# A change to a kernel

A Trainium2 kernel in Tile for eight cores. Each change is traced through the code before it is run; then its result is given, and at the end why.

## The inputs

From the reference program:

~~~python
kernel_name = 'mk_adj_resnorm_d4_adj_128_a78b43'
~~~

The reference program's inputs, by name, type and shape, before any split over the cores:

~~~text
x: bfloat16 [32, 512, 128]
adj: bfloat16 [512, 512]
L0_gnn_q: bfloat16 [128, 128]
L0_gnn_k: bfloat16 [128, 128]
L0_gnn_v: bfloat16 [128, 128]
L1_gnn_Wi: bfloat16 [128, 128]
L1_gnn_bi: bfloat16 [128]
L1_gnn_We: bfloat16 [256, 1]
L1_gnn_be: bfloat16 [1]
L1_gnn_Wn: bfloat16 [256, 128]
L1_gnn_bn: bfloat16 [128]
L1_gnn_Wm: bfloat16 [256, 128]
L1_gnn_bm: bfloat16 [128]
L2_gnn_weight: bfloat16 [3, 1, 128, 128]
L2_gnn_bias: bfloat16 [1, 1, 128]
L3_gnn_w3_w: bfloat16 [128, 256]
L3_gnn_w3_b: bfloat16 [128]
L3_gnn_u3_w: bfloat16 [128, 128]
L3_gnn_u3_b: bfloat16 [128]
L3_gnn_w4_w: bfloat16 [128, 256]
L3_gnn_w4_b: bfloat16 [128]
L3_gnn_w5_w: bfloat16 [128, 256]
L3_gnn_w5_b: bfloat16 [128]
L3_gnn_u5_w: bfloat16 [128, 128]
L3_gnn_u5_b: bfloat16 [128]
~~~

## The kernel

This version passes the check below.

~~~python
import math
from concourse import mybir
from concourse.libnrt import PhysicalAddress, get_dma_mask_from_physical, logical_to_physical_core_id
from concourse.masks import make_identity
ALU = mybir.AluOpType
ACT = mybir.ActivationFunctionType
F32 = mybir.dt.float32
F16 = mybir.dt.float16
BF16 = mybir.dt.bfloat16
NB = 4
P = 128
C = 4
N = 512
EPS = 1e-5
OFFSET = (0, 6, 9, 12)
def input_shard_spec():
    return {"x": (("core_a", "core_b", "hbm"), None, None)}
def kernel(tc, ins, outs):
    nc = tc.nc
    out = outs[0]
    import contextlib
    with contextlib.ExitStack() as ctx:
        const = ctx.enter_context(tc.sbuf_pool(name="const", bufs=1))
        keep = ctx.enter_context(tc.sbuf_pool(name="keep", bufs=1))
        work = ctx.enter_context(tc.sbuf_pool(name="work", bufs=1))
        psum = ctx.enter_context(tc.psum_pool(name="psum", bufs=1))
        def psB(dtype=F32, b=3):
            return psum.tile([P, 512], dtype, name=f"psB{b}", tag=f"B{b}", bufs=2)
        idb = const.tile([P, P], BF16, name="idb")
        make_identity(nc, idb[:])
        idh = const.tile([P, P], F16, name="idh")
        nc.gpsimd.tensor_copy(idh[:], idb[:])
        ones = const.tile([P, P], F16, name="ones")
        nc.vector.memset(ones[:], 1.0)
        half = const.tile([P, P], F16, name="half")
        nc.vector.memset(half[:], 0.5)
        neghalf = const.tile([P, 4], F32, name="neghalf")
        nc.vector.memset(neghalf[:], -0.5)
        sel = const.tile([P, P], BF16, name="sel")
        nc.gpsimd.memset(sel[:], 0.0)
        nc.gpsimd.memset(sel[0:1], 1.0)
        def load(name, src, shape, eng):
            t = const.tile(shape, BF16, name=name)
            eng.dma_start(out=t[:], in_=src)
            return t
        def load_x(b, eng):
            t = keep.tile([P, C, P], BF16, name=f"xb{b}")
            eng.dma_start(out=t[:], in_=ins["x"][b].rearrange("(p c) d -> p c d", c=C))
            return t
        xb = [None] * NB
        q_s = load("q_s", ins["L0_gnn_q"][:, :], [P, P], nc.sync)
        k_s = load("k_s", ins["L0_gnn_k"][:, :], [P, P], nc.scalar)
        xb[0] = load_x(0, nc.sync)
        xb[1] = load_x(1, nc.scalar)
        v_s = load("v_s", ins["L0_gnn_v"][:, :], [P, P], nc.scalar)
        adjb = load("adjb", ins["adj"][:, :].rearrange("(p c) m -> p c m", c=C), [P, C, N], nc.sync)
        bias_b = const.tile([P, 8], BF16, name="bias_b")
        cols = ["L1_gnn_bi", "L1_gnn_bn", "L3_gnn_w3_b", "L3_gnn_u3_b", "L3_gnn_w4_b", "L3_gnn_w5_b", "L3_gnn_u5_b"]
        def load_col(i):
            nc.gpsimd.dma_start(out=bias_b[:, i : i + 1], in_=ins[cols[i]][:].unsqueeze(1))
        Wi = load("Wi", ins["L1_gnn_Wi"][:, :], [P, P], nc.sync)
        for i in range(7):
            load_col(i)
        nc.gpsimd.dma_start(out=bias_b[:, 7:8], in_=ins["L1_gnn_be"][:].partition_broadcast(P))
        We = load("We", ins["L1_gnn_We"][:, :].rearrange("(t p) o -> p (t o)", p=P), [P, 2], nc.sync)
        Wn = load("Wn", ins["L1_gnn_Wn"][:, :].rearrange("(t p) o -> p t o", p=P), [P, 2, P], nc.sync)
        Wm = load("Wm", ins["L1_gnn_Wm"][:, :].rearrange("(t p) o -> p t o", p=P), [P, 2, P], nc.sync)
        bm = const.tile([P, P], BF16, name="bm")
        nc.sync.dma_start(out=bm[:], in_=ins["L1_gnn_bm"][:].partition_broadcast(P))
        xb[2] = load_x(2, nc.sync)
        xb[3] = load_x(3, nc.sync)
        W2 = load("W2", ins["L2_gnn_weight"][:, :, :, :].rearrange("k a c d -> c (k a) d"), [P, 3, P], nc.sync)
        b2 = const.tile([P, P], BF16, name="b2")
        nc.sync.dma_start(
            out=b2[:], in_=ins["L2_gnn_bias"][:, :, :].rearrange("a b d -> (a b d)").partition_broadcast(P)
        )
        w3 = load("w3", ins["L3_gnn_w3_w"][:, :], [P, 256], nc.sync)
        w4 = load("w4", ins["L3_gnn_w4_w"][:, :], [P, 256], nc.sync)
        w5 = load("w5", ins["L3_gnn_w5_w"][:, :], [P, 256], nc.sync)
        u3 = load("u3", ins["L3_gnn_u3_w"][:, :], [P, P], nc.sync)
        u5 = load("u5", ins["L3_gnn_u5_w"][:, :], [P, P], nc.sync)
        def transpose_to(dst, src, ident, dt):
            ps = psB(dt)
            nc.tensor.transpose(ps[:, 0:P], src, ident)
            nc.vector.tensor_copy(dst, ps[:, 0:P])
        qT = const.tile([P, P], BF16, name="qT")
        kT = const.tile([P, P], BF16, name="kT")
        M = const.tile([P, P], F16, name="M")
        adjT = const.tile([P, C, N], BF16, name="adjT")
        hm = const.tile([P, C, N], F16, name="hm")
        We_rep = const.tile([P, P], BF16, name="We_rep")
        bf = const.tile([P, 8], F32, name="bf")
        be = bf[:, 7:8]
        b1 = const.tile([P, 2], F32, name="b1")
        nb = const.tile([P, 2], F32, name="nb")
        bm1 = const.tile([P, P], F32, name="bm1")
        deg = const.tile([P, C], F32, name="deg")
        dv = const.tile([P, C], F32, name="dv")
        dg = const.tile([P, C, P], F16, name="dg")
        AhT = const.tile([P, C, N], F16, name="AhT")
        WA = const.tile([P, P], F16, name="WA")
        WB = const.tile([P, P], F16, name="WB")
        WC = const.tile([P, P], F16, name="WC")
        tw = const.tile([P, P], F32, name="tw")
        tw2 = const.tile([P, P], F32, name="tw2")
        nidb = const.tile([P, P], BF16, name="nidb")
        G3 = const.tile([P, 3, P], F16, name="G3")
        u3T = const.tile([P, P], BF16, name="u3T")
        u5T = const.tile([P, P], BF16, name="u5T")
        b_zr = const.tile([P, 4], F32, name="b_zr")
        def prep_qk():
            transpose_to(qT[:], q_s[:], idb[:], BF16)
            transpose_to(kT[:], k_s[:], idb[:], BF16)
            ps = psB()
            nc.tensor.matmul(ps[:, 0:P], lhsT=qT[:], rhs=kT[:], start=True, stop=True)
            nc.vector.tensor_scalar(M[:], ps[:, 0:P], 1.0 / (8.0 * math.sqrt(128.0)), None, ALU.mult)
        def prep_adj(m):
            ps = psB(BF16)
            for c in range(C):
                nc.tensor.transpose(ps[:, c * P : (c + 1) * P], adjb[:, c, m::4], idb[:])
            nc.vector.tensor_copy(adjT[:, m, :], ps[:])
        def prep_rest():
            nc.gpsimd.tensor_copy(We_rep[:], We[:, 1:2].to_broadcast([P, P]))
            nc.gpsimd.tensor_copy(bf[:], bias_b[:])
            nc.gpsimd.tensor_scalar(b1[:], bf[:, 0:2], 1.0, None, ALU.add)
            nc.gpsimd.tensor_scalar(nb[:], bf[:, 0:2], -1.0, None, ALU.mult)
            nc.gpsimd.tensor_tensor(b_zr[:, 0:1], bf[:, 2:3], bf[:, 3:4], ALU.add)
            nc.gpsimd.tensor_tensor(b_zr[:, 1:2], bf[:, 4:5], bf[:, 3:4], ALU.add)
            nc.gpsimd.tensor_tensor(b_zr[:, 2:3], bf[:, 5:6], bf[:, 6:7], ALU.add)
            yield
            nc.vector.tensor_scalar(hm[:], adjT[:], 0.0, 0.005, ALU.is_equal, ALU.mult)
            nc.vector.tensor_add(hm[:], hm[:], adjT[:])
            yield
            ps = psB()
            nc.tensor.matmul(ps[:, 0:P], lhsT=ones[:], rhs=Wm[:, 0], start=True, stop=True)
            nc.vector.tensor_sub(bm1[:], bm[:], ps[:, 0:P])
            yield
            ps = psB()
            for c in range(C):
                for m in range(C):
                    nc.tensor.matmul(
                        ps[:, c : c + 1], lhsT=adjT[:, m, c * P : (c + 1) * P], rhs=ones[:, 0:1],
                        start=m == 0, stop=m == C - 1,
                    )
            nc.vector.tensor_copy(deg[:], ps[:, 0:C])
            nc.gpsimd.tensor_tensor(dv[:], deg[:], neghalf[:], ALU.pow)
            yield
            for c in range(C):
                nc.vector.tensor_scalar(dg[:, c], idh[:], dv[:, c : c + 1], None, ALU.mult)
            for m in range(C):
                ps = psB()
                for c in range(C):
                    nc.tensor.matmul(
                        ps[:, c * P : (c + 1) * P], lhsT=adjb[:, c, m::4], rhs=dg[:, c], start=True, stop=True
                    )
                nc.scalar.activation(AhT[:, m], ps[:], ACT.Copy, scale=dv[:, m : m + 1])
                yield
            nc.gpsimd.tensor_tensor(tw[:], W2[:, 0], W2[:, 1], ALU.add)
            nc.gpsimd.tensor_tensor(WA[:], tw[:], W2[:, 2], ALU.add)
            nc.gpsimd.tensor_scalar(tw2[:], W2[:, 2], -4.0, None, ALU.mult)
            nc.gpsimd.tensor_tensor(WB[:], tw2[:], W2[:, 1], ALU.subtract)
            nc.gpsimd.tensor_scalar(WC[:], W2[:, 2], 2.0, None, ALU.mult)
            yield
            nc.gpsimd.tensor_scalar(nidb[:], idb[:], -1.0, None, ALU.mult)
            for i, terms in enumerate((((w3, idb), (w4, nidb)), ((w4, idb),), ((w5, idb),))):
                ps = psB()
                parts = [(w[:, h * P : (h + 1) * P], ident) for w, ident in terms for h in range(2)]
                for j, (w, ident) in enumerate(parts):
                    nc.tensor.matmul(ps[:, 0:P], lhsT=w, rhs=ident[:], start=j == 0, stop=j == len(parts) - 1)
                nc.vector.tensor_copy(G3[:, i], ps[:, 0:P])
                yield
            transpose_to(u3T[:], u3[:], idb[:], BF16)
            transpose_to(u5T[:], u5[:], idb[:], BF16)
            yield
        def ck(t, c):
            return t[:, c * P : (c + 1) * P]
        def copy_a(dst, src):
            nc.scalar.activation(dst, src, ACT.Copy)
        def layer_norm(b, s, dst):
            st = work.tile([P, C, 3], F32, name=f"st{b}")
            for h in range(2):
                nc.vector.bn_stats(
                    st[:, 2 * h : 2 * h + 2].rearrange("p j k -> p (j k)"),
                    s[:, 2 * h : 2 * h + 2].rearrange("p j d -> p d j"),
                )
            yield
            ve = work.tile([P, C], F32, name=f"ve{b}")
            rs = work.tile([P, C], F32, name=f"rs{b}")
            nc.gpsimd.tensor_scalar(ve[:], st[:, :, 2], 1.0 / P, EPS, ALU.mult, ALU.add)
            nc.gpsimd.tensor_tensor(rs[:], ve[:], neghalf[:], ALU.pow)
            yield
            for c in (3, 0, 1, 2):
                eng = nc.gpsimd if c == 3 else nc.vector
                eng.tensor_scalar(dst[:, c], s[:, c], st[:, c, 1:2], rs[:, c : c + 1], ALU.subtract, ALU.mult)
            yield
        def to_feature(b, dst, src, ident=None, dt=F16):
            ps = psB(dt, b)
            for c in range(C):
                nc.tensor.transpose(ck(ps, c), src[:, c], (ident or idh)[:])
            nc.vector.tensor_copy(dst[:], ps[:])
        def elu_plus_1(b, dst, ps, neg_bias, bias_plus_1):
            u = work.tile([P, N], F16, name=f"elu_u{b}", tag=f"d{b}")
            nc.scalar.activation(u[:], ps[:], ACT.Relu, bias=neg_bias, scale=-1.0)
            e = work.tile([P, N], F16, name=f"elu_e{b}", tag=f"b{b}")
            nc.scalar.activation(e[:], u[:], ACT.Exp, scale=-1.0)
            nc.vector.scalar_tensor_tensor(dst[:], ps[:], bias_plus_1, e[:], ALU.add, ALU.max)
        def weighted(b, pairs, src):
            halves = []
            for h in range(2):
                ps = psB(F32, b).rearrange("p (c f) -> p c f", c=2)
                for j in range(2):
                    for m in range(C):
                        nc.tensor.matmul(
                            ps[:, j, 0:129], lhsT=ck(pairs[:, m], 2 * h + j), rhs=src[:, m], start=m == 0, stop=m == C - 1
                        )
                halves.append(ps)
            return halves
        fin = keep.tile([P, NB, C, P], BF16, name="fin")
        def batch(b):
            xT = work.tile([P, N], BF16, name=f"xT{b}", tag=f"a{b}")
            to_feature(b, xT, xb[b], idb, BF16)
            if b == 0:
                prep_qk()
            yield
            YT = work.tile([P, N], F16, name=f"YT{b}", tag=f"b{b}")
            ps = psB(F32, b)
            nc.tensor.matmul(ps[:], lhsT=M[:], rhs=xT[:], start=True, stop=True)
            copy_a(YT[:], ps[:])
            yield
            th = work.tile([P, C, N], F16, name=f"th{b}", tag=f"T{b}")
            E = work.tile([P, C, N], F16, name=f"E{b}")
            for m in range(C):
                ps = psB(F32, b)
                nc.tensor.matmul(ps[:], lhsT=ck(xT, m), rhs=YT[:], start=True, stop=True)
                nc.scalar.activation(th[:, m], ps[:], ACT.Tanh)
                if b == 0:
                    prep_adj(m)
                if m % 2:
                    nc.scalar.activation(E[:, m - 1 : m + 1], th[:, m - 1 : m + 1], ACT.Exp, scale=8.0)
                    nc.vector.tensor_mul(E[:, m - 1 : m + 1], E[:, m - 1 : m + 1], adjT[:, m - 1 : m + 1])
                    yield
            xv = work.tile([P, C, 129], F16, name=f"xv{b}", tag=f"p{b}")
            nc.gpsimd.memset(xv[:, :, 128:129], 1.0)
            ps = psB(F32, b)
            for c in range(C):
                nc.tensor.matmul(ck(ps, c), lhsT=ck(xT, c), rhs=v_s[:], start=True, stop=True)
            copy_a(xv[:, :, 0:P], ps[:].rearrange("p (c d) -> p c d", c=C))
            yield
            halves = weighted(b, E, xv)
            rec = work.tile([P, C], F32, name=f"rec{b}")
            s = work.tile([P, C, P], F32, name=f"s{b}")
            for h, ps in enumerate(halves):
                nc.vector.reciprocal(rec[:, 2 * h : 2 * h + 2], ps[:, :, 128])
                for j in range(2):
                    c = 2 * h + j
                    nc.vector.scalar_tensor_tensor(
                        s[:, c], ps[:, j, 0:P], rec[:, c : c + 1], xb[b][:, c], ALU.mult, ALU.add
                    )
            yield
            x1 = work.tile([P, C, P], F16, name=f"x1_{b}")
            yield from layer_norm(b, s, x1)
            x1T = work.tile([P, N], F16, name=f"x1T{b}", tag=f"a{b}")
            to_feature(b, x1T, x1)
            x1b = work.tile([P, C, P], F32, name=f"x1b{b}")
            nc.gpsimd.tensor_tensor(x1b[:], x1[:], bm1[:].unsqueeze(1).to_broadcast([P, C, P]), ALU.add)
            yield
            xhT = work.tile([P, N], F16, name=f"xhT{b}", tag=f"c{b}")
            ps = psB(F32, b)
            nc.tensor.matmul(ps[:], lhsT=Wi[:], rhs=x1T[:], start=True, stop=True)
            elu_plus_1(b, xhT, ps, nb[:, 0:1], b1[:, 0:1])
            nc.vector.tensor_scalar(xhT[:], xhT[:], -1.0, None, ALU.add)
            yield
            ps = psB(F32, b)
            for c in range(C):
                nc.tensor.matmul(ps[:, c : c + 1], lhsT=ck(xhT, c), rhs=We[:, 0:1], start=True, stop=True)
            asb = work.tile([P, C], F32, name=f"asb{b}")
            nc.vector.tensor_scalar(asb[:], ps[:, 0:C], be, 0.5, ALU.add, ALU.mult)
            pt = psB(F32, b)
            nc.tensor.matmul(pt[:], lhsT=We_rep[:], rhs=xhT[:], start=True, stop=True)
            e = work.tile([P, C, N], F16, name=f"e{b}", tag=f"T{b}")
            for c in range(C):
                nc.scalar.activation(e[:, c], pt[:], ACT.Tanh, bias=asb[:, c : c + 1], scale=0.5)
            yield
            P1 = work.tile([P, C, P], F16, name=f"P1{b}", tag=f"p{b}")
            ps = psB(F32, b)
            for c in range(C):
                nc.tensor.matmul(ck(ps, c), lhsT=ck(xhT, c), rhs=Wn[:, 0], start=True, stop=True)
            nc.scalar.activation(P1[:], ps[:].rearrange("p (c d) -> p c d", c=C), ACT.Copy, scale=0.5)
            yield
            pr = psB(F32, b)
            pa = psB(F32, b)
            for h in range(2):
                eh = e[:, 2 * h : 2 * h + 2]
                nc.vector.tensor_scalar(eh, eh, 1.0, None, ALU.add)
                nc.vector.tensor_mul(eh, eh, hm[:, 2 * h : 2 * h + 2])
                for m in (2 * h, 2 * h + 1):
                    nc.tensor.matmul(pr[:], lhsT=half[:], rhs=e[:, m], start=m == 0, stop=m == C - 1)
                    nc.tensor.matmul(pa[:], lhsT=P1[:, m], rhs=e[:, m], start=m == 0, stop=False)
                yield
            xs = work.tile([P, N], F16, name=f"xs{b}", tag=f"d{b}")
            nc.vector.tensor_mul(xs[:], pr[:], xhT[:])
            nc.tensor.matmul(pa[:], lhsT=Wn[:, 1], rhs=xs[:], start=False, stop=True)
            yield
            rT = work.tile([P, N], F16, name=f"rT{b}", tag=f"a{b}")
            elu_plus_1(b, rT, pa, nb[:, 1:2], b1[:, 1:2])
            yield
            ps = psB(F32, b)
            for c in range(C):
                nc.tensor.matmul(ck(ps, c), lhsT=ck(rT, c), rhs=Wm[:, 0], start=True, stop=False)
                nc.tensor.matmul(ck(ps, c), lhsT=ck(xhT, c), rhs=Wm[:, 1], start=False, stop=True)
            s = work.tile([P, C, P], F32, name=f"s{b}")
            nc.vector.tensor_add(s[:], ps[:].rearrange("p (c d) -> p c d", c=C), x1b[:])
            yield
            x2 = work.tile([P, C, P], F16, name=f"x2_{b}")
            yield from layer_norm(b, s, x2)
            x2T = work.tile([P, N], F16, name=f"x2T{b}", tag=f"c{b}")
            to_feature(b, x2T, x2)
            yield
            U = work.tile([P, C, P], F16, name=f"U{b}", tag=f"b{b}")
            ps = psB(F32, b)
            for c in range(C):
                nc.tensor.matmul(ck(ps, c), lhsT=ck(x2T, c), rhs=WC[:], start=True, stop=True)
            copy_a(U[:], ps[:].rearrange("p (c d) -> p c d", c=C))
            yield
            def propagate(src, W, biased):
                ps = psB(F32, b)
                for c in range(C):
                    if biased:
                        nc.tensor.matmul(ck(ps, c), lhsT=sel[:], rhs=b2[:], start=True, stop=False)
                    nc.tensor.matmul(
                        ck(ps, c), lhsT=ck(x2T, c), rhs=W[:], start=not biased, stop=False
                    )
                    for m in range(C):
                        nc.tensor.matmul(
                            ck(ps, c), lhsT=ck(AhT[:, m], c), rhs=src[:, m], start=False, stop=m == C - 1,
                        )
                return ps[:].rearrange("p (c d) -> p c d", c=C)
            V = work.tile([P, C, P], F16, name=f"V{b}", tag=f"d{b}")
            copy_a(V[:], propagate(U, WB, False))
            yield
            s = work.tile([P, C, P], F32, name=f"s{b}")
            nc.vector.scalar_tensor_tensor(s[:], propagate(V, WA, True), 0.0, x2[:], ALU.max, ALU.add)
            yield
            x3 = work.tile([P, C, P], F16, name=f"x3_{b}")
            yield from layer_norm(b, s, x3)
            hT = work.tile([P, N], F16, name=f"hT{b}")
            to_feature(b, hT, x3)
            yield
            htok = x3
            for step in range(5):
                ps = psB(F32, b)
                for m in range(C):
                    nc.tensor.matmul(ps[:], lhsT=htok[:, m], rhs=adjT[:, m], start=m == 0, stop=m == C - 1)
                mT = work.tile([P, N], F16, name=f"mT{b}", tag=f"a{b}")
                copy_a(mT[:], ps[:])
                yield
                pg = psB(F32, b)
                nc.tensor.matmul(pg[:], lhsT=u3T[:], rhs=hT[:], start=True, stop=False)
                nc.tensor.matmul(pg[:], lhsT=G3[:, 1], rhs=mT[:], start=False, stop=True)
                r = work.tile([P, N], F16, name=f"r{b}", tag=f"c{b}")
                nc.scalar.activation(r[:], pg[:], ACT.Sigmoid, bias=b_zr[:, 1:2])
                yield
                rh = work.tile([P, N], F16, name=f"rh{b}", tag=f"d{b}")
                nc.vector.tensor_mul(rh[:], r[:], hT[:])
                ps = psB(F32, b)
                nc.tensor.matmul(ps[:], lhsT=G3[:, 2], rhs=mT[:], start=True, stop=False)
                nc.tensor.matmul(ps[:], lhsT=u5T[:], rhs=rh[:], start=False, stop=True)
                yield
                nc.tensor.matmul(pg[:], lhsT=G3[:, 0], rhs=mT[:], start=False, stop=True, skip_group_check=True)
                z = work.tile([P, N], F16, name=f"z{b}", tag=f"b{b}")
                nc.scalar.activation(z[:], pg[:], ACT.Sigmoid, bias=b_zr[:, 0:1])
                hv = work.tile([P, N], F16, name=f"hv{b}")
                nc.scalar.activation(hv[:], ps[:], ACT.Tanh, bias=b_zr[:, 2:3])
                nc.vector.tensor_sub(hv[:], hv[:], hT[:])
                nc.vector.tensor_mul(hv[:], hv[:], z[:])
                nc.vector.tensor_add(hT[:], hT[:], hv[:])
                yield
                ps = psB(F16, b)
                for c in range(C):
                    nc.tensor.transpose(ck(ps, c), ck(hT, c), idh[:])
                p3 = ps[:].rearrange("p (c d) -> p c d", c=C)
                if step < 4:
                    htok = work.tile([P, C, P], F16, name=f"htok{b}")
                    nc.vector.tensor_copy(htok[:], p3)
                    yield
            s = work.tile([P, C, P], F32, name=f"s{b}")
            nc.vector.tensor_add(s[:], p3, x3[:])
            yield from layer_norm(b, s, fin[:, b])
        every = keep.tile([P, 8, NB, C * P], BF16, name="every")
        with tc.collective(replica_groups=[list(range(8))], shared_outs=[every[:]], sems=NB) as cc:
            def gather(b):
                outv = out[:, :, :].rearrange("(r b) (p c) d -> b p r (c d)", b=NB, c=C)[b]
                finv = fin[:, b].rearrange("p c d -> p (c d)")
                for arm in tc.SwitchCoreId([mybir.EngineType.Pool, mybir.EngineType.SP], n=256):
                    rank = arm.logical % 8
                    chip = arm.logical - rank
                    dst = logical_to_physical_core_id(chip, arm.node_id_4)
                    if rank:
                        pa = PhysicalAddress.from_phys(dst, node_id=arm.node_id_4)
                        cc.remote_dma(
                            every[:, rank, b], finv, remote_sem=cc.sems[b], pid=pa.pnc, routing_id=pa.rid,
                            dma_engine_mask=get_dma_mask_from_physical(int(arm) % 128, dst),
                        )
                    else:
                        nc.sync.dma_start(out=outv[:, 0], in_=finv)
                        if b == first_gather:
                            cc.wait_entry_barrier(synchronizes=[every[:]])
                        total = 0
                        for r in range(1, 8):
                            src = logical_to_physical_core_id(chip + r, arm.node_id_4)
                            total += get_dma_mask_from_physical(src, dst).bit_count()
                        cc.wait_inc(cc.sems[b], total, acquire=[every[:, 1:8, b]])
                        nc.sync.dma_start(out=outv[:, 1:8], in_=every[:, 1:8, b])
            first_gather = 0
            live = [batch(b) for b in range(NB)]
            prep = prep_rest()
            age = [0] * NB
            rnd = 0
            while any(live):
                for b in range(NB):
                    if live[b] is None or rnd < OFFSET[b]:
                        continue
                    try:
                        next(live[b])
                    except StopIteration:
                        live[b] = None
                        gather(b)
                if rnd in (4, 5, 6) or rnd >= 9:
                    next(prep, None)
                rnd += 1
~~~

## The check

Each version is built for the chip and then run in the instruction-level simulator with its race detector on. The run must end, and the outputs must be finite and agree with the reference within bounds. A version can fail by a data race, a semaphore race, a deadlock, NaN or inf, wrong values, a read of memory that it has not written, or a refusal by the build. The simulator fills memory that was never written with NaN and refuses most reads of bytes that still belong to an earlier tile. Tile gives a tile its slot at its first write; tiles of one tag take their slots in the order in which the code first writes them, while other ready work may be reordered; a deadlock over slots is found when the kernel is built.

## Change 1, to the kernel above

~~~diff
--- before.py
+++ after.py
@@ -12,7 +12,7 @@
 C = 4
 N = 512
 EPS = 1e-5
-OFFSET = (0, 6, 9, 12)
+ORDER = "@@ORDER@@"
 def input_shard_spec():
     return {"x": (("core_a", "core_b", "hbm"), None, None)}
 def kernel(tc, ins, outs):
@@ -54,6 +54,8 @@
         xb[1] = load_x(1, nc.scalar)
         v_s = load("v_s", ins["L0_gnn_v"][:, :], [P, P], nc.scalar)
         adjb = load("adjb", ins["adj"][:, :].rearrange("(p c) m -> p c m", c=C), [P, C, N], nc.sync)
+        xb[2] = load_x(2, nc.sync)
+        xb[3] = load_x(3, nc.sync)
         bias_b = const.tile([P, 8], BF16, name="bias_b")
         cols = ["L1_gnn_bi", "L1_gnn_bn", "L3_gnn_w3_b", "L3_gnn_u3_b", "L3_gnn_w4_b", "L3_gnn_w5_b", "L3_gnn_u5_b"]
         def load_col(i):
@@ -67,8 +69,6 @@
         Wm = load("Wm", ins["L1_gnn_Wm"][:, :].rearrange("(t p) o -> p t o", p=P), [P, 2, P], nc.sync)
         bm = const.tile([P, P], BF16, name="bm")
         nc.sync.dma_start(out=bm[:], in_=ins["L1_gnn_bm"][:].partition_broadcast(P))
-        xb[2] = load_x(2, nc.sync)
-        xb[3] = load_x(3, nc.sync)
         W2 = load("W2", ins["L2_gnn_weight"][:, :, :, :].rearrange("k a c d -> c (k a) d"), [P, 3, P], nc.sync)
         b2 = const.tile([P, P], BF16, name="b2")
         nc.sync.dma_start(
@@ -79,10 +79,12 @@
         w5 = load("w5", ins["L3_gnn_w5_w"][:, :], [P, 256], nc.sync)
         u3 = load("u3", ins["L3_gnn_u3_w"][:, :], [P, P], nc.sync)
         u5 = load("u5", ins["L3_gnn_u5_w"][:, :], [P, P], nc.sync)
-        def transpose_to(dst, src, ident, dt):
-            ps = psB(dt)
-            nc.tensor.transpose(ps[:, 0:P], src, ident)
+        def transpose_to(dst, src):
+            ps = psB(BF16)
+            nc.tensor.transpose(ps[:, 0:P], src, idb[:])
+            yield
             nc.vector.tensor_copy(dst, ps[:, 0:P])
+            yield
         qT = const.tile([P, P], BF16, name="qT")
         kT = const.tile([P, P], BF16, name="kT")
         M = const.tile([P, P], F16, name="M")
@@ -108,17 +110,13 @@
         u3T = const.tile([P, P], BF16, name="u3T")
         u5T = const.tile([P, P], BF16, name="u5T")
         b_zr = const.tile([P, 4], F32, name="b_zr")
-        def prep_qk():
-            transpose_to(qT[:], q_s[:], idb[:], BF16)
-            transpose_to(kT[:], k_s[:], idb[:], BF16)
-            ps = psB()
-            nc.tensor.matmul(ps[:, 0:P], lhsT=qT[:], rhs=kT[:], start=True, stop=True)
-            nc.vector.tensor_scalar(M[:], ps[:, 0:P], 1.0 / (8.0 * math.sqrt(128.0)), None, ALU.mult)
         def prep_adj(m):
             ps = psB(BF16)
             for c in range(C):
                 nc.tensor.transpose(ps[:, c * P : (c + 1) * P], adjb[:, c, m::4], idb[:])
+            yield
             nc.vector.tensor_copy(adjT[:, m, :], ps[:])
+            yield
         def prep_rest():
             nc.gpsimd.tensor_copy(We_rep[:], We[:, 1:2].to_broadcast([P, P]))
             nc.gpsimd.tensor_copy(bf[:], bias_b[:])
@@ -127,14 +125,19 @@
             nc.gpsimd.tensor_tensor(b_zr[:, 0:1], bf[:, 2:3], bf[:, 3:4], ALU.add)
             nc.gpsimd.tensor_tensor(b_zr[:, 1:2], bf[:, 4:5], bf[:, 3:4], ALU.add)
             nc.gpsimd.tensor_tensor(b_zr[:, 2:3], bf[:, 5:6], bf[:, 6:7], ALU.add)
-            yield
-            nc.vector.tensor_scalar(hm[:], adjT[:], 0.0, 0.005, ALU.is_equal, ALU.mult)
-            nc.vector.tensor_add(hm[:], hm[:], adjT[:])
+            nc.gpsimd.tensor_scalar(nidb[:], idb[:], -1.0, None, ALU.mult)
             yield
             ps = psB()
             nc.tensor.matmul(ps[:, 0:P], lhsT=ones[:], rhs=Wm[:, 0], start=True, stop=True)
+            yield
             nc.vector.tensor_sub(bm1[:], bm[:], ps[:, 0:P])
             yield
+            for h in range(2):
+                two = slice(2 * h, 2 * h + 2)
+                nc.vector.tensor_scalar(hm[:, two], adjT[:, two], 0.0, 0.005, ALU.is_equal, ALU.mult)
+                yield
+                nc.vector.tensor_add(hm[:, two], hm[:, two], adjT[:, two])
+                yield
             ps = psB()
             for c in range(C):
                 for m in range(C):
@@ -142,188 +145,225 @@
                         ps[:, c : c + 1], lhsT=adjT[:, m, c * P : (c + 1) * P], rhs=ones[:, 0:1],
                         start=m == 0, stop=m == C - 1,
                     )
+            yield
             nc.vector.tensor_copy(deg[:], ps[:, 0:C])
+            yield
             nc.gpsimd.tensor_tensor(dv[:], deg[:], neghalf[:], ALU.pow)
             yield
+            nc.gpsimd.tensor_scalar(WC[:], W2[:, 2], 2.0, None, ALU.mult)
+            yield
+            nc.gpsimd.tensor_scalar(tw2[:], W2[:, 2], -4.0, None, ALU.mult)
+            nc.gpsimd.tensor_tensor(WB[:], tw2[:], W2[:, 1], ALU.subtract)
+            yield
+            nc.gpsimd.tensor_tensor(tw[:], W2[:, 0], W2[:, 1], ALU.add)
+            nc.gpsimd.tensor_tensor(WA[:], tw[:], W2[:, 2], ALU.add)
+            yield
             for c in range(C):
                 nc.vector.tensor_scalar(dg[:, c], idh[:], dv[:, c : c + 1], None, ALU.mult)
+            yield
             for m in range(C):
                 ps = psB()
                 for c in range(C):
                     nc.tensor.matmul(
                         ps[:, c * P : (c + 1) * P], lhsT=adjb[:, c, m::4], rhs=dg[:, c], start=True, stop=True
                     )
-                nc.scalar.activation(AhT[:, m], ps[:], ACT.Copy, scale=dv[:, m : m + 1])
-                yield
-            nc.gpsimd.tensor_tensor(tw[:], W2[:, 0], W2[:, 1], ALU.add)
-            nc.gpsimd.tensor_tensor(WA[:], tw[:], W2[:, 2], ALU.add)
-            nc.gpsimd.tensor_scalar(tw2[:], W2[:, 2], -4.0, None, ALU.mult)
-            nc.gpsimd.tensor_tensor(WB[:], tw2[:], W2[:, 1], ALU.subtract)
-            nc.gpsimd.tensor_scalar(WC[:], W2[:, 2], 2.0, None, ALU.mult)
-            yield
-            nc.gpsimd.tensor_scalar(nidb[:], idb[:], -1.0, None, ALU.mult)
+                yield
+                if m % 2:
+                    nc.scalar.activation(AhT[:, m], ps[:], ACT.Copy, scale=dv[:, m : m + 1])
+                else:
+                    nc.vector.tensor_scalar(AhT[:, m], ps[:], dv[:, m : m + 1], None, ALU.mult)
+                yield
             for i, terms in enumerate((((w3, idb), (w4, nidb)), ((w4, idb),), ((w5, idb),))):
                 ps = psB()
                 parts = [(w[:, h * P : (h + 1) * P], ident) for w, ident in terms for h in range(2)]
                 for j, (w, ident) in enumerate(parts):
                     nc.tensor.matmul(ps[:, 0:P], lhsT=w, rhs=ident[:], start=j == 0, stop=j == len(parts) - 1)
+                yield
                 nc.vector.tensor_copy(G3[:, i], ps[:, 0:P])
                 yield
-            transpose_to(u3T[:], u3[:], idb[:], BF16)
-            transpose_to(u5T[:], u5[:], idb[:], BF16)
-            yield
+            yield from transpose_to(u3T[:], u3[:])
+            yield from transpose_to(u5T[:], u5[:])
         def ck(t, c):
             return t[:, c * P : (c + 1) * P]
+        def tok(ps):
+            return ps[:].rearrange("p (c d) -> p c d", c=C)
         def copy_a(dst, src):
             nc.scalar.activation(dst, src, ACT.Copy)
-        def layer_norm(b, s, dst):
-            st = work.tile([P, C, 3], F32, name=f"st{b}")
-            for h in range(2):
+        def layer_norm(b, s, dst, chunks=range(C)):
+            first, n = chunks[0], len(chunks)
+            st = work.tile([P, C, 3], F32, name=f"st{b}_{first}")
+            for h in range(n // 2):
+                two = slice(first + 2 * h, first + 2 * h + 2)
                 nc.vector.bn_stats(
-                    st[:, 2 * h : 2 * h + 2].rearrange("p j k -> p (j k)"),
-                    s[:, 2 * h : 2 * h + 2].rearrange("p j d -> p d j"),
+                    st[:, two].rearrange("p j k -> p (j k)"), s[:, two].rearrange("p j d -> p d j")
                 )
-            yield
-            ve = work.tile([P, C], F32, name=f"ve{b}")
-            rs = work.tile([P, C], F32, name=f"rs{b}")
-            nc.gpsimd.tensor_scalar(ve[:], st[:, :, 2], 1.0 / P, EPS, ALU.mult, ALU.add)
-            nc.gpsimd.tensor_tensor(rs[:], ve[:], neghalf[:], ALU.pow)
-            yield
-            for c in (3, 0, 1, 2):
-                eng = nc.gpsimd if c == 3 else nc.vector
+                yield
+            ve = work.tile([P, C], F32, name=f"ve{b}_{first}")
+            rs = work.tile([P, C], F32, name=f"rs{b}_{first}")
+            sl = slice(first, first + n)
+            nc.gpsimd.tensor_scalar(ve[:, sl], st[:, sl, 2], 1.0 / P, EPS, ALU.mult, ALU.add)
+            yield
+            nc.gpsimd.tensor_tensor(rs[:, sl], ve[:, sl], neghalf[:, sl], ALU.pow)
+            yield
+            for c in chunks:
+                eng = nc.gpsimd if c == C - 1 and n == C else nc.vector
                 eng.tensor_scalar(dst[:, c], s[:, c], st[:, c, 1:2], rs[:, c : c + 1], ALU.subtract, ALU.mult)
-            yield
+                yield
         def to_feature(b, dst, src, ident=None, dt=F16):
             ps = psB(dt, b)
             for c in range(C):
                 nc.tensor.transpose(ck(ps, c), src[:, c], (ident or idh)[:])
+            yield
             nc.vector.tensor_copy(dst[:], ps[:])
+            yield
         def elu_plus_1(b, dst, ps, neg_bias, bias_plus_1):
             u = work.tile([P, N], F16, name=f"elu_u{b}", tag=f"d{b}")
             nc.scalar.activation(u[:], ps[:], ACT.Relu, bias=neg_bias, scale=-1.0)
+            yield
             e = work.tile([P, N], F16, name=f"elu_e{b}", tag=f"b{b}")
             nc.scalar.activation(e[:], u[:], ACT.Exp, scale=-1.0)
+            yield
             nc.vector.scalar_tensor_tensor(dst[:], ps[:], bias_plus_1, e[:], ALU.add, ALU.max)
-        def weighted(b, pairs, src):
-            halves = []
+            yield
+        fin = keep.tile([P, NB, C, P], BF16, name="fin")
+        def batch(b):
+            xT = work.tile([P, N], BF16, name=f"xT{b}", tag=f"a{b}")
+            yield from to_feature(b, xT, xb[b], idb, BF16)
+            if b == 0:
+                yield from transpose_to(qT[:], q_s[:])
+                yield from transpose_to(kT[:], k_s[:])
+                ps = psB()
+                nc.tensor.matmul(ps[:, 0:P], lhsT=qT[:], rhs=kT[:], start=True, stop=True)
+                yield
+                nc.vector.tensor_scalar(M[:], ps[:, 0:P], 1.0 / (8.0 * math.sqrt(128.0)), None, ALU.mult)
+                yield
+            YT = work.tile([P, N], F16, name=f"YT{b}", tag=f"b{b}")
+            ps = psB(F32, b)
+            nc.tensor.matmul(ps[:], lhsT=M[:], rhs=xT[:], start=True, stop=True)
+            yield
+            copy_a(YT[:], ps[:])
+            yield
+            th = work.tile([P, C, N], F16, name=f"th{b}", tag=f"T{b}")
+            E = work.tile([P, C, N], F16, name=f"E{b}")
+            for m in range(C):
+                ps = psB(F32, b)
+                nc.tensor.matmul(ps[:], lhsT=ck(xT, m), rhs=YT[:], start=True, stop=True)
+                yield
+                nc.scalar.activation(th[:, m], ps[:], ACT.Tanh)
+                yield
+                if b == 0:
+                    yield from prep_adj(m)
+                if m % 2:
+                    two = slice(m - 1, m + 1)
+                    nc.scalar.activation(E[:, two], th[:, two], ACT.Exp, scale=8.0)
+                    yield
+                    nc.vector.tensor_mul(E[:, two], E[:, two], adjT[:, two])
+                    yield
+            xv = work.tile([P, C, 129], F16, name=f"xv{b}", tag=f"p{b}")
+            nc.gpsimd.memset(xv[:, :, 128:129], 1.0)
+            ps = psB(F32, b)
+            for c in range(C):
+                nc.tensor.matmul(ck(ps, c), lhsT=ck(xT, c), rhs=v_s[:], start=True, stop=True)
+            yield
+            copy_a(xv[:, :, 0:P], tok(ps))
+            yield
+            rec = work.tile([P, C], F32, name=f"rec{b}")
+            s = work.tile([P, C, P], F32, name=f"s{b}")
             for h in range(2):
                 ps = psB(F32, b).rearrange("p (c f) -> p c f", c=2)
                 for j in range(2):
                     for m in range(C):
                         nc.tensor.matmul(
-                            ps[:, j, 0:129], lhsT=ck(pairs[:, m], 2 * h + j), rhs=src[:, m], start=m == 0, stop=m == C - 1
+                            ps[:, j, 0:129], lhsT=ck(E[:, m], 2 * h + j), rhs=xv[:, m], start=m == 0, stop=m == C - 1
                         )
-                halves.append(ps)
-            return halves
-        fin = keep.tile([P, NB, C, P], BF16, name="fin")
-        def batch(b):
-            xT = work.tile([P, N], BF16, name=f"xT{b}", tag=f"a{b}")
-            to_feature(b, xT, xb[b], idb, BF16)
-            if b == 0:
-                prep_qk()
-            yield
-            YT = work.tile([P, N], F16, name=f"YT{b}", tag=f"b{b}")
-            ps = psB(F32, b)
-            nc.tensor.matmul(ps[:], lhsT=M[:], rhs=xT[:], start=True, stop=True)
-            copy_a(YT[:], ps[:])
-            yield
-            th = work.tile([P, C, N], F16, name=f"th{b}", tag=f"T{b}")
-            E = work.tile([P, C, N], F16, name=f"E{b}")
-            for m in range(C):
-                ps = psB(F32, b)
-                nc.tensor.matmul(ps[:], lhsT=ck(xT, m), rhs=YT[:], start=True, stop=True)
-                nc.scalar.activation(th[:, m], ps[:], ACT.Tanh)
-                if b == 0:
-                    prep_adj(m)
-                if m % 2:
-                    nc.scalar.activation(E[:, m - 1 : m + 1], th[:, m - 1 : m + 1], ACT.Exp, scale=8.0)
-                    nc.vector.tensor_mul(E[:, m - 1 : m + 1], E[:, m - 1 : m + 1], adjT[:, m - 1 : m + 1])
-                    yield
-            xv = work.tile([P, C, 129], F16, name=f"xv{b}", tag=f"p{b}")
-            nc.gpsimd.memset(xv[:, :, 128:129], 1.0)
-            ps = psB(F32, b)
-            for c in range(C):
-                nc.tensor.matmul(ck(ps, c), lhsT=ck(xT, c), rhs=v_s[:], start=True, stop=True)
-            copy_a(xv[:, :, 0:P], ps[:].rearrange("p (c d) -> p c d", c=C))
-            yield
-            halves = weighted(b, E, xv)
-            rec = work.tile([P, C], F32, name=f"rec{b}")
-            s = work.tile([P, C, P], F32, name=f"s{b}")
-            for h, ps in enumerate(halves):
+                yield
                 nc.vector.reciprocal(rec[:, 2 * h : 2 * h + 2], ps[:, :, 128])
+                yield
                 for j in range(2):
                     c = 2 * h + j
                     nc.vector.scalar_tensor_tensor(
                         s[:, c], ps[:, j, 0:P], rec[:, c : c + 1], xb[b][:, c], ALU.mult, ALU.add
                     )
-            yield
+                yield
             x1 = work.tile([P, C, P], F16, name=f"x1_{b}")
             yield from layer_norm(b, s, x1)
             x1T = work.tile([P, N], F16, name=f"x1T{b}", tag=f"a{b}")
-            to_feature(b, x1T, x1)
+            yield from to_feature(b, x1T, x1)
             x1b = work.tile([P, C, P], F32, name=f"x1b{b}")
             nc.gpsimd.tensor_tensor(x1b[:], x1[:], bm1[:].unsqueeze(1).to_broadcast([P, C, P]), ALU.add)
             yield
             xhT = work.tile([P, N], F16, name=f"xhT{b}", tag=f"c{b}")
             ps = psB(F32, b)
             nc.tensor.matmul(ps[:], lhsT=Wi[:], rhs=x1T[:], start=True, stop=True)
-            elu_plus_1(b, xhT, ps, nb[:, 0:1], b1[:, 0:1])
+            yield
+            yield from elu_plus_1(b, xhT, ps, nb[:, 0:1], b1[:, 0:1])
             nc.vector.tensor_scalar(xhT[:], xhT[:], -1.0, None, ALU.add)
             yield
             ps = psB(F32, b)
             for c in range(C):
                 nc.tensor.matmul(ps[:, c : c + 1], lhsT=ck(xhT, c), rhs=We[:, 0:1], start=True, stop=True)
+            pt = psB(F32, b)
+            nc.tensor.matmul(pt[:], lhsT=We_rep[:], rhs=xhT[:], start=True, stop=True)
+            yield
             asb = work.tile([P, C], F32, name=f"asb{b}")
             nc.vector.tensor_scalar(asb[:], ps[:, 0:C], be, 0.5, ALU.add, ALU.mult)
-            pt = psB(F32, b)
-            nc.tensor.matmul(pt[:], lhsT=We_rep[:], rhs=xhT[:], start=True, stop=True)
+            yield
+            P1 = work.tile([P, C, P], F16, name=f"P1{b}", tag=f"p{b}")
+            ps = psB(F32, b)
+            for c in range(C):
+                nc.tensor.matmul(ck(ps, c), lhsT=ck(xhT, c), rhs=Wn[:, 0], start=True, stop=True)
+            yield
             e = work.tile([P, C, N], F16, name=f"e{b}", tag=f"T{b}")
-            for c in range(C):
-                nc.scalar.activation(e[:, c], pt[:], ACT.Tanh, bias=asb[:, c : c + 1], scale=0.5)
-            yield
-            P1 = work.tile([P, C, P], F16, name=f"P1{b}", tag=f"p{b}")
-            ps = psB(F32, b)
-            for c in range(C):
-                nc.tensor.matmul(ck(ps, c), lhsT=ck(xhT, c), rhs=Wn[:, 0], start=True, stop=True)
-            nc.scalar.activation(P1[:], ps[:].rearrange("p (c d) -> p c d", c=C), ACT.Copy, scale=0.5)
+            nc.scalar.activation(e[:, 0], pt[:], ACT.Tanh, bias=asb[:, 0:1], scale=0.5)
+            yield
+            nc.scalar.activation(e[:, 1], pt[:], ACT.Tanh, bias=asb[:, 1:2], scale=0.5)
+            yield
+            nc.scalar.activation(P1[:], tok(ps), ACT.Copy, scale=0.5)
+            yield
+            nc.scalar.activation(e[:, 2], pt[:], ACT.Tanh, bias=asb[:, 2:3], scale=0.5)
+            yield
+            nc.scalar.activation(e[:, 3], pt[:], ACT.Tanh, bias=asb[:, 3:4], scale=0.5)
             yield
             pr = psB(F32, b)
             pa = psB(F32, b)
             for h in range(2):
                 eh = e[:, 2 * h : 2 * h + 2]
                 nc.vector.tensor_scalar(eh, eh, 1.0, None, ALU.add)
+                yield
                 nc.vector.tensor_mul(eh, eh, hm[:, 2 * h : 2 * h + 2])
+                yield
                 for m in (2 * h, 2 * h + 1):
                     nc.tensor.matmul(pr[:], lhsT=half[:], rhs=e[:, m], start=m == 0, stop=m == C - 1)
+                for m in (2 * h, 2 * h + 1):
                     nc.tensor.matmul(pa[:], lhsT=P1[:, m], rhs=e[:, m], start=m == 0, stop=False)
                 yield
             xs = work.tile([P, N], F16, name=f"xs{b}", tag=f"d{b}")
             nc.vector.tensor_mul(xs[:], pr[:], xhT[:])
+            yield
             nc.tensor.matmul(pa[:], lhsT=Wn[:, 1], rhs=xs[:], start=False, stop=True)
             yield
             rT = work.tile([P, N], F16, name=f"rT{b}", tag=f"a{b}")
-            elu_plus_1(b, rT, pa, nb[:, 1:2], b1[:, 1:2])
-            yield
-            ps = psB(F32, b)
-            for c in range(C):
-                nc.tensor.matmul(ck(ps, c), lhsT=ck(rT, c), rhs=Wm[:, 0], start=True, stop=False)
-                nc.tensor.matmul(ck(ps, c), lhsT=ck(xhT, c), rhs=Wm[:, 1], start=False, stop=True)
+            yield from elu_plus_1(b, rT, pa, nb[:, 1:2], b1[:, 1:2])
+            ps = psB(F32, b)
+            for c in range(C):
+                nc.tensor.matmul(ck(ps, c), lhsT=ck(xhT, c), rhs=Wm[:, 1], start=True, stop=False)
+                nc.tensor.matmul(ck(ps, c), lhsT=ck(rT, c), rhs=Wm[:, 0], start=False, stop=True)
+            yield
             s = work.tile([P, C, P], F32, name=f"s{b}")
-            nc.vector.tensor_add(s[:], ps[:].rearrange("p (c d) -> p c d", c=C), x1b[:])
+            nc.vector.tensor_add(s[:], tok(ps), x1b[:])
             yield
             x2 = work.tile([P, C, P], F16, name=f"x2_{b}")
             yield from layer_norm(b, s, x2)
             x2T = work.tile([P, N], F16, name=f"x2T{b}", tag=f"c{b}")
-            to_feature(b, x2T, x2)
-            yield
+            yield from to_feature(b, x2T, x2)
             U = work.tile([P, C, P], F16, name=f"U{b}", tag=f"b{b}")
             ps = psB(F32, b)
             for c in range(C):
                 nc.tensor.matmul(ck(ps, c), lhsT=ck(x2T, c), rhs=WC[:], start=True, stop=True)
-            copy_a(U[:], ps[:].rearrange("p (c d) -> p c d", c=C))
-            yield
-            def propagate(src, W, biased):
-                ps = psB(F32, b)
+            yield
+            copy_a(U[:], tok(ps))
+            yield
+            def propagate(ps, src, W, biased):
                 for c in range(C):
                     if biased:
                         nc.tensor.matmul(ck(ps, c), lhsT=sel[:], rhs=b2[:], start=True, stop=False)
@@ -334,58 +374,93 @@
                         nc.tensor.matmul(
                             ck(ps, c), lhsT=ck(AhT[:, m], c), rhs=src[:, m], start=False, stop=m == C - 1,
                         )
-                return ps[:].rearrange("p (c d) -> p c d", c=C)
+                    if c % 2:
+                        yield
             V = work.tile([P, C, P], F16, name=f"V{b}", tag=f"d{b}")
-            copy_a(V[:], propagate(U, WB, False))
+            ps = psB(F32, b)
+            yield from propagate(ps, U, WB, False)
+            copy_a(V[:], tok(ps))
             yield
             s = work.tile([P, C, P], F32, name=f"s{b}")
-            nc.vector.scalar_tensor_tensor(s[:], propagate(V, WA, True), 0.0, x2[:], ALU.max, ALU.add)
+            ps = psB(F32, b)
+            yield from propagate(ps, V, WA, True)
+            nc.vector.scalar_tensor_tensor(s[:], tok(ps), 0.0, x2[:], ALU.max, ALU.add)
             yield
             x3 = work.tile([P, C, P], F16, name=f"x3_{b}")
             yield from layer_norm(b, s, x3)
             hT = work.tile([P, N], F16, name=f"hT{b}")
-            to_feature(b, hT, x3)
-            yield
+            yield from to_feature(b, hT, x3)
             htok = x3
             for step in range(5):
-                ps = psB(F32, b)
-                for m in range(C):
-                    nc.tensor.matmul(ps[:], lhsT=htok[:, m], rhs=adjT[:, m], start=m == 0, stop=m == C - 1)
+                halves = [slice(0, 256), slice(256, 512)] if b == NB - 1 and step > 2 else [slice(0, N)]
                 mT = work.tile([P, N], F16, name=f"mT{b}", tag=f"a{b}")
-                copy_a(mT[:], ps[:])
-                yield
-                pg = psB(F32, b)
-                nc.tensor.matmul(pg[:], lhsT=u3T[:], rhs=hT[:], start=True, stop=False)
-                nc.tensor.matmul(pg[:], lhsT=G3[:, 1], rhs=mT[:], start=False, stop=True)
                 r = work.tile([P, N], F16, name=f"r{b}", tag=f"c{b}")
-                nc.scalar.activation(r[:], pg[:], ACT.Sigmoid, bias=b_zr[:, 1:2])
-                yield
                 rh = work.tile([P, N], F16, name=f"rh{b}", tag=f"d{b}")
-                nc.vector.tensor_mul(rh[:], r[:], hT[:])
-                ps = psB(F32, b)
-                nc.tensor.matmul(ps[:], lhsT=G3[:, 2], rhs=mT[:], start=True, stop=False)
-                nc.tensor.matmul(ps[:], lhsT=u5T[:], rhs=rh[:], start=False, stop=True)
-                yield
-                nc.tensor.matmul(pg[:], lhsT=G3[:, 0], rhs=mT[:], start=False, stop=True, skip_group_check=True)
                 z = work.tile([P, N], F16, name=f"z{b}", tag=f"b{b}")
-                nc.scalar.activation(z[:], pg[:], ACT.Sigmoid, bias=b_zr[:, 0:1])
                 hv = work.tile([P, N], F16, name=f"hv{b}")
-                nc.scalar.activation(hv[:], ps[:], ACT.Tanh, bias=b_zr[:, 2:3])
-                nc.vector.tensor_sub(hv[:], hv[:], hT[:])
-                nc.vector.tensor_mul(hv[:], hv[:], z[:])
-                nc.vector.tensor_add(hT[:], hT[:], hv[:])
-                yield
-                ps = psB(F16, b)
-                for c in range(C):
-                    nc.tensor.transpose(ck(ps, c), ck(hT, c), idh[:])
-                p3 = ps[:].rearrange("p (c d) -> p c d", c=C)
                 if step < 4:
-                    htok = work.tile([P, C, P], F16, name=f"htok{b}")
-                    nc.vector.tensor_copy(htok[:], p3)
-                    yield
-            s = work.tile([P, C, P], F32, name=f"s{b}")
-            nc.vector.tensor_add(s[:], p3, x3[:])
-            yield from layer_norm(b, s, fin[:, b])
+                    newtok = work.tile([P, C, P], F16, name=f"htok{b}")
+                else:
+                    s = work.tile([P, C, P], F32, name=f"s{b}")
+                def half_step(k):
+                    w = k.stop - k.start
+                    ps = psB(F32, b)[:, 0:w]
+                    for m in range(C):
+                        nc.tensor.matmul(ps, lhsT=htok[:, m], rhs=adjT[:, m, k], start=m == 0, stop=m == C - 1)
+                    yield
+                    copy_a(mT[:, k], ps)
+                    yield
+                    pg = psB(F32, b)[:, 0:w]
+                    nc.tensor.matmul(pg, lhsT=u3T[:], rhs=hT[:, k], start=True, stop=False)
+                    nc.tensor.matmul(pg, lhsT=G3[:, 1], rhs=mT[:, k], start=False, stop=True)
+                    yield
+                    nc.scalar.activation(r[:, k], pg, ACT.Sigmoid, bias=b_zr[:, 1:2])
+                    yield
+                    ps = psB(F32, b)[:, 0:w]
+                    nc.tensor.matmul(ps, lhsT=G3[:, 2], rhs=mT[:, k], start=True, stop=False)
+                    nc.tensor.matmul(
+                        pg, lhsT=G3[:, 0], rhs=mT[:, k], start=False, stop=True, skip_group_check=True
+                    )
+                    yield
+                    nc.vector.tensor_mul(rh[:, k], r[:, k], hT[:, k])
+                    yield
+                    nc.tensor.matmul(ps, lhsT=u5T[:], rhs=rh[:, k], start=False, stop=True)
+                    yield
+                    nc.scalar.activation(z[:, k], pg, ACT.Sigmoid, bias=b_zr[:, 0:1])
+                    yield
+                    nc.scalar.activation(hv[:, k], ps, ACT.Tanh, bias=b_zr[:, 2:3])
+                    yield
+                    nc.vector.tensor_sub(hv[:, k], hv[:, k], hT[:, k])
+                    yield
+                    nc.vector.tensor_mul(hv[:, k], hv[:, k], z[:, k])
+                    yield
+                    nc.vector.tensor_add(hT[:, k], hT[:, k], hv[:, k])
+                    yield
+                    cs = range(k.start // P, k.stop // P)
+                    sl = slice(cs[0], cs[-1] + 1)
+                    ps = psB(F16, b)[:, 0:w]
+                    for i, c in enumerate(cs):
+                        nc.tensor.transpose(ck(ps, i), ck(hT, c), idh[:])
+                    yield
+                    p3 = ps.rearrange("p (c d) -> p c d", d=P)
+                    if step < 4:
+                        nc.vector.tensor_copy(newtok[:, sl], p3)
+                        yield
+                    else:
+                        nc.vector.tensor_add(s[:, sl], p3, x3[:, sl])
+                        yield
+                        yield from layer_norm(b, s, fin[:, b], cs)
+                parts = [half_step(k) for k in halves]
+                while parts:
+                    for part in list(parts):
+                        try:
+                            next(part)
+                        except StopIteration:
+                            parts.remove(part)
+                            continue
+                        yield
+                if step < 4:
+                    htok = newtok
         every = keep.tile([P, 8, NB, C * P], BF16, name="every")
         with tc.collective(replica_groups=[list(range(8))], shared_outs=[every[:]], sems=NB) as cc:
             def gather(b):
@@ -411,20 +486,33 @@
                             total += get_dma_mask_from_physical(src, dst).bit_count()
                         cc.wait_inc(cc.sems[b], total, acquire=[every[:, 1:8, b]])
                         nc.sync.dma_start(out=outv[:, 1:8], in_=every[:, 1:8, b])
+            streams = {str(b): batch(b) for b in range(NB)}
+            streams["p"] = prep_rest()
             first_gather = 0
-            live = [batch(b) for b in range(NB)]
-            prep = prep_rest()
-            age = [0] * NB
+            seen = set()
+            log = []
+            def names():
+                new = [x.name for x in nc.cur_bb.bb.instructions if x.name not in seen]
+                seen.update(new)
+                return new
+            names()
+            live = dict(streams)
             rnd = 0
-            while any(live):
-                for b in range(NB):
-                    if live[b] is None or rnd < OFFSET[b]:
+            pos = {k: 0 for k in live}
+            while live:
+                for k in list(live):
+                    if k == "p" and rnd < 36:
+                        continue
+                    if k != "p" and k != "0" and rnd < 12 * int(k):
                         continue
                     try:
-                        next(live[b])
+                        next(live[k])
+                        log.append((k, names()))
                     except StopIteration:
-                        live[b] = None
-                        gather(b)
-                if rnd in (4, 5, 6) or rnd >= 9:
-                    next(prep, None)
+                        del live[k]
+                        if k != "p":
+                            gather(int(k))
+                            names()
                 rnd += 1
+            import json
+            print("GROUPS" + json.dumps(log) + "END")
~~~

### Trace

1. Inventory, in diff order.
 - `OFFSET` becomes the unused string `ORDER`. The `xb[2]` and `xb[3]` loads move earlier on the sync queue.
 - `transpose_to`, `prep_adj`, `to_feature` and `elu_plus_1` become generators. `prep_qk` and `weighted` are inlined.
 - `prep_rest` is reordered: `hm` in halves, `nidb` first, `AhT` alternating ScalarE and VectorE.
 - `layer_norm` takes `chunks`; its statistics tiles are named `st{b}_{first}`, `ve{b}_{first}`, `rs{b}_{first}`.
 - `P1`'s matmul and the four `e` Tanh calls are interleaved. The `Wm` terms swap order.
 - The recurrent step becomes `half_step(k)`, two generators when `b == NB - 1 and step > 2`.
 - The driver uses streams "0".."3" and "p": batch b starts at round 12b, prep at round 36. Instruction names are logged and printed. `gather` is unchanged.

2. Emission order for batch 0, one `next` per round. xT takes 0-1, qT 2-3, kT 4-5, M 6-7, YT 8-9. For m=0: matmul 10, Tanh 11, adjT[0] 12-13. For m=1: 14-17, Exp 18, multiply 19. For m=2: 20-23. For m=3: matmul 24, Tanh 25, transposes 26, copy of adjT[3] 27, Exp 28, multiply 29.

3. Does batch 1 read adjT before it is written? Batch 1: xT 12-13, YT 14-15 (M was written in 7), m=0 16-17, m=1 18-19, Exp 20, multiply 21. That reads adjT[0:2], complete in 17. Then m=2 22-23, m=3 24-25, Exp 26, multiply 27, reading adjT[2:4]. adjT[3] is also copied in 27, but `for k in list(live)` visits "0" before "1". The write precedes the read in trace order, with no slack, and Tile then adds the RAW wait.

4. Prep results against their first readers. Prep has 32 steps, rounds 36-67: bf/b1/nb/We_rep 36, bm1 38, hm 39-42, deg matmul 43, dv 45, WC 46, WB 47, WA 48, dg 49, AhT 50-57, G3 58-63, u3T and u5T 64-67. Batch 0: xv 30-31, weighted 32-37, layer_norm 38-45, x1T 46-47, x1b 48, xhT matmul 49; batch 1 runs two rounds ahead. The earliest bm1 read is batch 1 at 46, after 38. hm is first read at 61, WC at 83, AhT at 85. The recurrent steps, reading G3, come later still. Each write comes first.

5. PSUM: four tags times `bufs=2` fill eight banks. Tag B3 is shared by batch 3, prep and batch 0's preparation. Batch 0 uses it in rounds 2-27, one tile at a time. In rounds 36-67 prep holds at most one tile. Batch 3 in those rounds runs xT, YT, four score tiles, xv, two weighted halves (54-59) and layer_norm (60-67), also one at a time. Two slots suffice. Batch 3's pairs (`ps` and `pt`, `pr` and `pa`) come after 67.

6. Pairs within a batch: `ps` and `pt` are written together, `ps` is released by `asb`, then P1's `ps` is written while `pt` lives: two. P1's copy and the last Tanh precede `pr` and `pa`. Two is never exceeded.

7. Split steps, batch 3, steps 3 and 4. The halves alternate: ps(A), ps(B), copies, pg(A), pg(B), r(A), r(B), then `ps` of the `G3[:, 2]` matmul for A. Both slots now hold pg(A) and pg(B): a third live tile. Is this a deadlock? pg(A) still needs `G3[:, 0]` and the z Sigmoid. Neither reads the blocked `ps`: the matmul takes `mT[:, k]`, z takes pg and `b_zr`. Those are ready work that may go ahead of the blocked first write; z's tag b3 is free, as the previous z was last read in the preceding step. After z(A), pg(A) frees a slot, and likewise for B. The wait has an exit, provided the scheduler passes over the blocked matmul.

8. Accumulation. The Trainium skill's PSUM page states that `first_mm` clears bits for the whole bank over the written quadrants. The late `G3[:, 0]` matmul with `start=False` relies on pg's bits. The intervening `start=True` matmul goes to another tile, hence another bank, so pg's bits stay set. Swapping the `Wm` terms keeps one start and one stop per chunk, and earlier chunks are already finished.

9. Half-step data: `htok` is rebound only after both parts end. All four chunks of old htok are read by ps(A) and ps(B) before the first `newtok` write; rounds of `parts` keep that order. hT is updated per column half and transposed for its own chunks, `range(0,2)` or `range(2,4)`. `layer_norm(..., cs)` writes st[0:2] and st[2:4] in separately named tiles and reads the same slices. No unwritten column is read.

10. SBUF tags with one slot: xT (a) is last read by xv before x1T; xs (d) by the pa matmul before the second `elu_u`; xhT (c) by the Wm matmul before x2T; U (b) and V (d) before z and rh. Growth is three small tiles for batch 3. `AhT` on VectorE has one PSUM input, an fp32 [P,1] scalar and an SBUF output, which is legal.

11. Gather order. Batch 0 has 14 extra steps (6 for q/k/M, 8 for adjT), and batch 1 starts 12 rounds later. Batch 1 therefore ends two rounds before batch 0, and `gather(1)` is traced before `gather(0)`. Yet `first_gather = 0`, so rank 0 traces `cc.wait_inc(cc.sems[1], ...)` and its read of `every` before `wait_entry_barrier`. Does this break anything? Each batch has its own semaphore and slice of `every`, and the read waits for the full count, so delivered data is ordered. A peer's arrival does not depend on rank 0's wait by any printed line. Whether the collective context refuses a receive before the barrier wait is not printed, and the Trainium skill does not say.

12. Logging reads `x.name` and prints; it emits no instruction.

13. Forecast: arithmetic, tags and trace order hold. The riskiest new access is batch 1's round-27 adjT read, closed by `for k in list(live)`. The residual risks are the late entry-barrier wait and the third B3 tile in the split steps. Neither is a shown failure, so a pass is expected with limited confidence.

Verdict before the run: it passes the check (chance of passing: 57 in 100).

### Result

The version passed the check.

## Why change 1 passed

A near version read memory that it had not written, or went out of bounds:

~~~text
concourse.bass_interp.WorkerFailure: Worker process crashed during simulation: 1 (exit code 1), 2 (exit code 1), 3 (exit code 1), 4 (exit code 1), 5 (exit code 1), 6 (exit code 1), 7 (exit code 1), 8 (exit code 1)
Worker 1 raised RuntimeError: Attempt to read data for sbuf tensor adjT_174 (id: 36) accessed memory that's partially uninitialized
(The other workers' errors are in this exception's `raised`, and on stderr.)
~~~

From that version to this one:

~~~diff
--- before.py
+++ after.py
@@ -502,5 +502,5 @@
             while live:
                 for k in list(live):
-                    if k == "p" and rnd < 20:
+                    if k == "p" and rnd < 36:
                         continue
                     if k != "p" and k != "0" and rnd < 12 * int(k):
~~~

The place that broke in the near version was `prep_rest`'s own read of `adjT`, which batch 0 fills one slice at a time. Counting one `next` per round, batch 0 copies adjT[0], [1], [2] and [3] in rounds 13, 17, 23 and 27.

The second `hm` half reads `adjT[:, two]` for slices 2 and 3 in the sixth step of prep. With `if k == "p" and rnd < 36`, that step falls in round 41, fourteen rounds after the last copy. The `deg` matmul, which reads all four slices, falls in round 43.

The near version differs only in `rnd < 20`. Its sixth step falls in round 25, when adjT[2] is written and adjT[3] is not; the add in round 26 is early too. Its first `hm` half, round 23, and its `deg` matmul, round 27 with "p" visited after "0", come after their writes. The message names `adjT_174` as "partially uninitialized", which fits. It does not name the reader. The only reads of adjT[3] emitted before its copy are the second-half `tensor_scalar` and the add, and the add takes the `tensor_scalar`'s result, so the `tensor_scalar` reads first.

The deciding rule comes from the code and from how Tile tracks dependencies through access history: a wait arises from a write that the code has already issued, so a read emitted first has nothing to wait for. Refusal of unwritten bytes is the checker's rule.

On a chip. No chip run of this version is shown, and a pass in the simulator leaves that open.

The trace in hindsight. Step 2 decided it, with step 4's prep rounds: adjT[3] in 27, `hm` in 39-42. Step 4 tested only prep's results against their readers; prep's own read of adjT, where the near version broke, was never compared with 27, though its numbers suffice.

Step 6 is false as worded: "Two is never exceeded." In batch 3's split steps the `G3[:, 2]` tile is a third request while pg(A) and pg(B) hold both slots, as step 7 itself counts. Step 1 has a small slip too: it is P1's copy, not its matmul, that now stands between the Tanh calls; the matmul moved ahead of all four.

The pass settles step 7's proviso about the scheduler passing the blocked matmul, and step 11's late `wait_entry_barrier`, for this build and simulator run. Step 7 had leaned on the check's statement that other ready work may be reordered, step 11 on collective behaviour that is not printed. Step 13's batch 1 read in round 27 is real and has no slack.

To carry over. When a change splits a producer into steps and starts a consumer stream at a fixed round, count the round of that stream's own first read of each slice against the round that writes the slice, besides checking its results against later readers.
